# A change to a kernel

A Trainium2 kernel in raw Bass. Each change is traced through the code before it is run; then its result is given, and at the end why.

## The inputs

The reference program's inputs, by name, type and shape:

~~~text
x: float32 [8, 64, 256, 256]
L0_conv_gamma: float32 [1]
L1_conv_z: float32 [1, 256, 33]
L1_conv_Xw1: float32 [33, 64]
L1_conv_Xb1: float32 [64]
L1_conv_Xw2: float32 [64, 64]
L1_conv_Xb2: float32 [64]
L1_conv_Xw3: float32 [64, 64]
L1_conv_Xb3: float32 [64]
L1_conv_Xwo: float32 [64, 64]
L1_conv_Xfreq: float32 [1, 64]
L1_conv_Yw1: float32 [33, 64]
L1_conv_Yb1: float32 [64]
L1_conv_Yw2: float32 [64, 64]
L1_conv_Yb2: float32 [64]
L1_conv_Yw3: float32 [64, 64]
L1_conv_Yb3: float32 [64]
L1_conv_Ywo: float32 [64, 64]
L1_conv_Yfreq: float32 [1, 64]
L1_conv_bias: float32 [64]
L2_conv_v: float32 [2, 1, 1, 256, 256]
L2_conv_conv_w: float32 [2, 64, 64]
L2_conv_tau: float32 [2, 1, 1, 256, 256]
L3_conv_z: float32 [1, 256, 33]
L3_conv_Xw1: float32 [33, 64]
L3_conv_Xb1: float32 [64]
L3_conv_Xw2: float32 [64, 64]
L3_conv_Xb2: float32 [64]
L3_conv_Xw3: float32 [64, 64]
L3_conv_Xb3: float32 [64]
L3_conv_Xwo: float32 [64, 64]
L3_conv_Xfreq: float32 [1, 64]
L3_conv_Yw1: float32 [33, 64]
L3_conv_Yb1: float32 [64]
L3_conv_Yw2: float32 [64, 64]
L3_conv_Yb2: float32 [64]
L3_conv_Yw3: float32 [64, 64]
L3_conv_Yb3: float32 [64]
L3_conv_Ywo: float32 [64, 64]
L3_conv_Yfreq: float32 [1, 64]
L3_conv_bias: float32 [64]
~~~

## The kernel

This version passes the check below.

~~~python
from contextlib import ExitStack
import numpy as np
import concourse.bass as bass
from concourse import mybir
F32 = mybir.dt.float32
F32R = mybir.dt.float32r
BF16 = mybir.dt.bfloat16
ALU = mybir.AluOpType
ACT = mybir.ActivationFunctionType
AX_X = mybir.AxisListType.X
C = 64
N = 256
H = 128
EMB = 33
ORDER = 64
QROW = N + H
CR = 5
ROWS = 4
CHUNKS = N // (2 * ROWS)
GP = 16
GCH = N * N // H // (2 * GP)
LX1, LY1, LX3, LY3 = range(4)
def haar_order(middle):
    left, right = [], []
    for level in range(7, 0, -1):
        first, count = N >> level, N >> level
        left += range(first, first + count // 2)
        right += range(first + count // 2, first + count)
    return left + [0, 1] + right if middle else [0] + left + [1] + right
def haar_signs(order):
    s, logs = np.zeros((N, N), np.float32), np.zeros(N, np.int64)
    for row, coef in enumerate(order):
        level = 8 if coef < 2 else 8 - (int(coef).bit_length() - 1)
        at = 0 if coef < 2 else (coef - (N >> level)) << level
        s[row, at:at + (1 << level)] = 1.0
        if coef:
            s[row, at + (1 << level) // 2:at + (1 << level)] = -1.0
        logs[row] = level
    return s, logs
def quads(eng, count, lags, step, size=4):
    for j in range(size):
        step(0, j, [lag <= j for lag in range(lags + 1)])
    with eng.Fori(1, count) as q:
        for j in range(size):
            step(q, j, [True] * (lags + 1))
    for j in range(lags):
        step(count, j, [lag > j for lag in range(lags + 1)])
def build(nc, x_pix, x_rows, gamma, zt, w1, w23, wo, b123, freq, bias, v, tau, cw, decay, signs_fwd, signs_inv,
          scales, twoeye, fulleye, zeros,
          block_fwd, block_inv, out):
    B = x_pix.shape[0]
    ctx = ExitStack()
    with ctx:
        def sb(name, shape, dt=F32):
            return ctx.enter_context(nc.sbuf_tensor(name, shape, dt))
        def sem(name):
            return ctx.enter_context(nc.semaphore(name))
        filt = nc.dram_tensor("filt", (4, C, QROW), F32, kind="Internal").ap()
        coef = nc.dram_tensor("coef", (C, H, 2 * N), F32, kind="Internal").ap()
        field = sb("field", [128, 2, C, N])
        rows = sb("rows", [128, 2, ROWS, N])
        work = sb("work", [128, 8192])
        pix = work[:, 0:2 * GP * 2 * C].rearrange("p (b j n) -> p b j n", b=2, j=GP)
        o = 0
        def part(shape):
            nonlocal o
            size = int(np.prod(shape))
            view = work[:, o:o + size]
            o += size
            names = "abcd"[:len(shape)]
            return view.rearrange(f"p ({' '.join(names)}) -> p {' '.join(names)}", **dict(zip(names, shape)))
        held = work[:, 4096:6144].rearrange("p (b n) -> p b n", b=2)
        tab_a = part([4, N])
        tab_b = part([4, N])
        img = part([4, 2, N])
        mid = part([2, 2, N])
        res = part([2, 2, N])
        split_a = sb("split_a", [128, 2, 2, N], F32R)
        split_b = sb("split_b", [128, 2, 2, N], F32R)
        s_fwd = sb("s_fwd", [128, 2, H + 2], F32R)
        s_inv = sb("s_inv", [128, 2, N], F32R)
        s_fwd_half = sb("s_fwd_half", [128, H], F32R)
        s_inv_half = sb("s_inv_half", [128, H], F32R)
        v_t = sb("v_t", [128, 2, CHUNKS, 16])
        tau_t = sb("tau_t", [128, 2, CHUNKS, 16])
        sgn = sb("sgn", [128, 2, 1024], BF16)
        mag = sb("mag", [128, 2, 1024])
        pair_sum = sb("pair_sum", [128, 2, 512])
        mix_w = sb("mix_w", [128, 2 * C])
        chan_w = sb("chan_w", [128, 4 * C])
        eye = sb("eye", [128, 128])
        eye2 = sb("eye2", [128, C])
        zero = sb("zero", [128, 2 * C])
        bias1 = sb("bias1", [128, C])
        bias3 = sb("bias3", [128, C])
        gam = sb("gam", [C, 1])
        col = sb("col", [C, 8])
        ps = ctx.enter_context(nc.psum_tensor("ps", [128, 8, 512], F32))
        mag_rows = mag[:].rearrange("p b (r n) -> p b r n", r=ROWS)
        mix_rows = [rows[:, 0], rows[:, 1], mag_rows[:, 0], mag_rows[:, 1]]
        flat = "p a b n -> p (a b n)"
        crows = [split_a[:].rearrange(flat).bitcast(F32), split_b[:].rearrange(flat).bitcast(F32),
                 rows[:, 0].rearrange("p r n -> p (r n)"), rows[:, 1].rearrange("p r n -> p (r n)")]
        spare = pair_sum[:].rearrange("p b n -> p (b n)")
        att_s = spare[:, 0:C]
        rev = spare[0:C, C:2 * C]
        prob = spare[0:C, 2 * C:3 * C]
        mix_2 = spare[0:C, 3 * C:5 * C].rearrange("p (s c) -> p s c", s=2)
        detail_row = spare[0:1, 8 * C:8 * C + N]
        big = field[:].rearrange("p a c n -> p (a c n)")
        f_zt = big[0:EMB, 0:2 * N].rearrange("p (l n) -> p l n", l=2)
        f_w1 = big[0:EMB, 512:512 + 4 * ORDER].rearrange("p (f n) -> p f n", f=4)
        f_w = big[0:ORDER, 1024:1024 + 12 * ORDER].rearrange("p (f n) -> p f n", f=12)
        f_b = big[0:ORDER, 2048:2048 + 12]
        f_q = big[0:ORDER, 2064:2064 + 4]
        f_dec = big[0:C, 2304:2304 + N]
        f_y = big[0:ORDER, 3072:4096]
        f_k = big[0:ORDER, 4096:5120]
        f_h = big[0:ORDER, 5120:6144]
        f_out = big[0:C, 6144:6144 + 4 * QROW].rearrange("p (f n) -> p f n", f=4)
        f_sf = big[:, 8192:8192 + 2 * (H + 2)].rearrange("p (a n) -> p a n", a=2)
        f_si = big[:, 8704:8704 + 2 * N].rearrange("p (a n) -> p a n", a=2)
        f_sc = big[:, 9216:9216 + 1024]
        f_tau = big[:, 10240:10240 + 1024]
        f_bf = big[:, 11264:11264 + H]
        f_bi = big[:, 11392:11392 + H]
        consts_in = sem("consts_in")
        filters_out = sem("filters_out")
        dve_init, pe_init, act_init = sem("dve_init"), sem("pe_init"), sem("act_init")
        pix_in = [sem("pix_in0"), sem("pix_in1")]
        rows_in = [sem(f"rows_in{i}") for i in range(4)]
        crows_in = [sem(f"crows_in{i}") for i in range(4)]
        ftab_in = [sem(f"ftab_in{i}") for i in range(4)]
        itab_in = [sem(f"itab_in{i}") for i in range(4)]
        coef_out = [sem("coef_out0"), sem("coef_out1")]
        y_out = [sem("y_out0"), sem("y_out1")]
        soft_aux = sem("soft_aux")
        gram_chunk, gram_done = sem("gram_chunk"), sem("gram_done")
        att_copied, att_summed, soft_dve, exp_done, mix_2_ready, mix_t, mix_w_ready = (
            sem(n) for n in ("att_copied", "att_summed", "soft_dve", "exp_done", "mix_2_ready", "mix_t",
                             "mix_w_ready"))
        mix_mm, mixed_dve, mixed_act = sem("mix_mm"), sem("mixed_dve"), sem("mixed_act")
        f_img, f_mm1, f_mid, f_mm2, f_x1, f_x1hi, f_x1lo, f_mm3, f_hi, f_lo, f_mm4, f_copied, f_res = (
            sem("f_" + n) for n in ("img", "mm1", "mid", "mm2", "x1", "x1hi", "x1lo", "mm3", "hi", "lo",
                                    "mm4", "copied", "res"))
        c_mm, c_copy, c_scaled, c_abs, c_sign, c_less, c_relu, c_mult, c_pair, c_field = (
            sem("c_" + n) for n in ("mm", "copy", "scaled", "abs", "sign", "less", "relu", "mult", "pair", "field"))
        i_hi, i_lo, i_mm5, i_detail, i_halves, i_mhi, i_mlo, i_mm6, i_img, i_mm7, i_mid, i_mm8, i_res = (
            sem("i_" + n) for n in ("hi", "lo", "mm5", "detail", "halves", "mhi", "mlo", "mm6", "img", "mm7", "mid", "mm8", "res"))
        block = ctx.enter_context(nc.Block())
        def batches(eng, body):
            with eng.Fori(0, B - 1) as b:
                body(b, False)
            body(B - 1, True)
        def banks(d):
            return ps[:, 2 * d:2 * d + 2, :].rearrange("p b n -> p (b n)")
        def window(f, c):
            row = filt[f, bass.ds(c, 1), :]
            return bass.AP(row.tensor, row.offset, [[1, H], [1, N]])
        @block.sync
        def _(sp):
            loads = [(f_zt, zt), (f_w1, w1), (f_w, w23), (f_b, b123), (f_q, freq), (f_dec, decay),
                     (f_sf, signs_fwd), (f_si, signs_inv), (f_sc, scales), (f_tau, tau),
                     (v_t[:].rearrange("p a k i -> p (a k i)"), v), (chan_w[:], cw), (eye2[:], twoeye), (eye[:], fulleye),
                     (zero[:], zeros), (f_w[:, 8:12, :], wo),
                     (bias1[:], bias[0].partition_broadcast(128)), (bias3[:], bias[1].partition_broadcast(128)),
                     (gam[:], gamma.partition_broadcast(C)), (f_bf, block_fwd), (f_bi, block_inv)]
            loads[2] = (f_w[:, 0:8, :], w23)
            for dst, src in loads:
                sp.dma_start(dst, src).then_inc(consts_in, 16)
            def load_pix(gb, j, buf):
                sp.wait_ge(gram_chunk, GCH * gb + j - 1 + CR)
                sp.nop(nofuse=True)
                src = x_pix[bass.ds(gb, 1), bass.ds(j, 1), :, :].rearrange("b g p n -> (b g p) n")
                dst = pix[:, buf].rearrange("p j n -> p (j n)")
                part_n = GP * 2 * C // 2
                for c in range(2):
                    sp.dma_start(dst[:, part_n * c:part_n * c + part_n], src[:, part_n * c:part_n * c + part_n])\
                        .then_inc(pix_in[buf], 16)
            with sp.Fori(0, GCH // 2) as jj:
                for buf in range(2):
                    load_pix(0, 2 * jj + buf, buf)
            sp.wait_ge(dve_init, 100)
            sp.nop(nofuse=True)
            sp.dma_start(filt.rearrange("f c n -> c f n"), f_out).then_inc(filters_out, 16)
            def load_rows(b, k, buf):
                src = x_rows[bass.ds(b, 1), bass.ds(k, 1), :, :].rearrange("b k p n -> (b k p) n")
                sp.dma_start(mix_rows[buf].rearrange("p r w -> p (r w)"), src).then_inc(rows_in[buf], 16)
            def batch(b, last):
                with sp.Fori(1, CHUNKS // 4) as kk:
                    for buf in range(4):
                        k = 4 * kk + buf
                        sp.wait_ge(mix_mm, 32 * b + k - 3 + CR)
                        sp.nop(nofuse=True)
                        load_rows(b, k, buf)
                sp.wait_ge(gram_done, b + 1)
                sp.nop(nofuse=True)
                def fwd(q, j, on):
                    d, n = j, 64 * b + 4 * q + j
                    if on[0]:
                        sp.wait_ge(f_mm2, n - 3 + CR)
                        sp.nop(nofuse=True)
                        sp.dma_start(tab_a[:, d % 4, :], window(LY1, 4 * q + d)).then_inc(ftab_in[d % 4], 16)
                        sp.dma_start(tab_b[:, d % 4, :], window(LX1, 4 * q + d)).then_inc(ftab_in[d % 4], 16)
                quads(sp, 16, 0, fwd)
                for s in coef_out:
                    sp.wait_ge(s, 16 * (32 * b + 32) + 16)
                sp.nop(nofuse=True)
                sp.wait_ge(mix_mm, 32 * b + 32 + CR)
                sp.nop(nofuse=True)
                chunks = coef.rearrange("c (s t) n -> (c s) (t n)", s=2)
                def load_coef(k, buf, freed):
                    sp.wait_ge(c_copy, 64 * b + freed + CR)
                    sp.nop(nofuse=True)
                    sp.dma_start(crows[buf], chunks[:, bass.ds(1024 * k, 1024)]).then_inc(crows_in[buf], 16)
                for k in range(4):
                    load_coef(k, k, 0)
                    if k % 2 and not last:
                        load_pix(b + 1, k // 2, k // 2)
                with sp.Fori(0, CHUNKS // 4 - 1) as kk:
                    for jj in range(4):
                        if jj % 2 and not last:
                            load_pix(b + 1, 2 * kk + jj // 2 + 2, jj // 2)
                        load_coef(4 * kk + jj + 4, jj, 8 * kk + 2 * jj + 2)
                if not last:
                    sp.wait_ge(gram_done, b + 2)
                    sp.nop(nofuse=True)
                    sp.wait_ge(c_copy, 64 * b + 64 + CR)
                    sp.wait_ge(c_pair, 64 * b + 64 + CR)
                    sp.nop(nofuse=True)
                def inv(q, j, on):
                    d, n = j, 64 * b + 4 * q + j
                    if on[0]:
                        sp.wait_ge(i_mm8, n - 3 + CR)
                        sp.nop(nofuse=True)
                        sp.dma_start(tab_a[:, d % 4, :], window(LX3, 4 * q + d)).then_inc(itab_in[d % 4], 16)
                        sp.dma_start(tab_b[:, d % 4, :], window(LY3, 4 * q + d)).then_inc(itab_in[d % 4], 16)
                    if on[4]:
                        sp.wait_ge(i_res, n - 4 + 1 + CR)
                        sp.nop(nofuse=True)
                        dst = out[bass.ds(b, 1), bass.ds(4 * q + j - 4, 1), :, :]
                        sp.dma_start(dst.rearrange("b o (a p) n -> p (b o a) n", p=H), res[:, j % 2, :, :])\
                            .then_inc(y_out[j % 2], 16)
                if not last:
                    for buf in range(4):
                        load_rows(b + 1, buf, buf)
                quads(sp, 16, 4, inv)
            for buf in range(4):
                load_rows(0, buf, buf)
            sp.wait_ge(filters_out, 16)
            sp.nop(nofuse=True)
            batches(sp, batch)
            for s in y_out:
                sp.wait_ge(s, 16 * 32 * B + 16)
        @block.tensor
        def _(pe):
            for s in (gram_chunk, mix_mm, f_mm1, f_mm2, f_mm3, f_mm4, c_mm, c_copy, i_mm5, i_mm6, i_mm7, i_mm8):
                pe.sem_inc(s, CR)
            pe.wait_ge(consts_in, 16 * 21)
            def gram_edge(start):
                return nc.tensor.matmul(ps[:, 7, 0:2 * C], zero[:, :], zero[:, :],
                                        start=start, stop=not start, skip_group_check=True)
            def gram_part(gq, buf, j0, count, first):
                if first:
                    pe.wait_ge(pix_in[buf], 32 * gq + 32)
                for j in range(j0, j0 + count):
                    mm = nc.tensor.matmul(ps[:, 7, 0:2 * C], pix[:, buf, j, :], pix[:, buf, j, :],
                                          start=False, stop=False, skip_group_check=True)
                return mm
            gram_edge(True)
            for layer in range(4):
                if layer:
                    pe.wait_ge(act_init, layer)
                for f in range(4):
                    weights = f_w[:, 4 * (layer - 1) + f, :] if layer else f_w1[:, f, :]
                    points = f_h[:, N * f:N * f + N] if layer else f_zt[:, f // 2, :]
                    mm = nc.tensor.matmul(ps[0:ORDER, f, 0:N], weights, points, start=True, stop=True)
                mm.then_inc(pe_init, 1)
                for g in range(4):
                    gram_part(2 * layer + g // 2, g % 2, 0, GP, True).then_inc(gram_chunk, 1)
            gram_edge(False).then_inc(gram_done, 1)
            def toeplitz(bank, src, tab):
                for half in range(2):
                    o_ps = ps[:, bank, N * half:N * half + N]
                    nc.tensor.matmul(o_ps, src[:, 0, H * half:H * half + H], tab[:, N - 1::-1],
                                     start=True, stop=False)
                    mm = nc.tensor.matmul(o_ps[:, H:N], src[:, 1, H * half:H * half + H], tab[:, N - 1:H - 1:-1],
                                          start=False, stop=True)
                return mm
            def haar_fwd(bank, src):
                for half in range(2):
                    for kh in range(2):
                        o_ps = ps[:, bank, N * half + (H - 2) * kh:N * half + (H - 2) * kh + H + 2]
                        for piece in range(2):
                            mm = nc.tensor.matmul(o_ps, src[:, piece, kh, H * half:H * half + H], s_fwd[:, kh, :],
                                                  start=(kh == 0 and piece == 0), stop=(kh == 1 and piece == 1),
                                                  skip_group_check=True)
                return mm
            def haar_inv(bank, src):
                for half in range(2):
                    for kh in range(2):
                        for piece in range(2):
                            mm = nc.tensor.matmul(ps[:, bank, N * half:N * half + N],
                                                  src[:, piece, kh, H * half:H * half + H], s_inv[:, kh, :],
                                                  start=(kh == 0 and piece == 0), stop=(kh == 1 and piece == 1))
                return mm
            def haar_halves(bank, src, signs):
                for piece in range(2):
                    mm = nc.tensor.matmul(ps[:, bank, :], signs[:, :], src[:, piece].rearrange("p a n -> p (a n)"),
                                          start=(piece == 0), stop=(piece == 1))
                return mm
            def attention(b):
                pe.wait_ge(att_copied, b + 1)
                nc.tensor.matmul(ps[0:C, 6, 0:C], eye2[:, :], att_s[:, :], start=True, stop=True)\
                    .then_inc(att_summed, 1)
                pe.wait_ge(mix_2_ready, b + 1)
                nc.tensor.matmul(ps[:, 6, 0:C], mix_2.rearrange("c s d -> c (s d)"), eye2[0:C, :],
                                 start=True, stop=True).then_inc(mix_t, 1)
            attention(0)
            def batch(b, last):
                pe.wait_ge(mix_w_ready, b + 1)
                pe.wait_ge(dve_init, 101)
                pe.nop(nofuse=True)
                with pe.Fori(0, CHUNKS // 4) as kk:
                    for buf in range(4):
                        k = 4 * kk + buf
                        pe.wait_ge(rows_in[buf], 16 * (8 * b + kk) + 16)
                        pe.wait_ge(mixed_dve, 32 * b + k - 1 + CR)
                        pe.wait_ge(mixed_act, 32 * b + k - 1 + CR)
                        for wh in range(2):
                            o_ps = ps[:, 2 * (buf % 2) + wh, :].rearrange("p (s r c) -> p s r c", s=2, r=ROWS)
                            for r in range(ROWS):
                                mm = nc.tensor.matmul(o_ps[:, :, r, :], mix_rows[buf][:, r, H * wh:H * wh + H],
                                                      mix_w[:, :], start=True, stop=True)
                        mm.then_inc(mix_mm, 1)
                pe.wait_ge(mixed_dve, 32 * b + 32 + CR)
                pe.wait_ge(mixed_act, 32 * b + 32 + CR)
                pe.nop(nofuse=True)
                def fwd(q, j, on):
                    n = 64 * b + 4 * q + j
                    if on[0]:
                        pe.wait_ge(f_img, n + 1 + CR)
                        pe.wait_ge(ftab_in[j % 4], 32 * (16 * b + q) + 32)
                        pe.wait_ge(f_mid, n + CR)
                        toeplitz(0, img[:, j % 4], tab_a[:, j % 4]).then_inc(f_mm1, 1)
                    if on[1]:
                        d = j - 1
                        pe.wait_ge(f_mid, n + CR)
                        pe.wait_ge(f_x1lo, n - 1 - 1 + CR)
                        toeplitz(1 + d % 2, mid[:, d % 2], tab_b[:, d % 4]).then_inc(f_mm2, 1)
                    if on[2]:
                        d = j - 2
                        pe.wait_ge(f_x1hi, n - 1 + CR)
                        pe.wait_ge(f_x1lo, n - 1 + CR)
                        pe.wait_ge(f_lo, n - 2 - 1 + CR)
                        haar_fwd(3 + d % 2, split_a).then_inc(f_mm3, 1)
                    if on[3]:
                        pe.wait_ge(f_hi, n - 2 + CR)
                        pe.wait_ge(f_lo, n - 2 + CR)
                        pe.wait_ge(f_res, n - 3 + CR)
                        haar_halves(5, split_b, s_fwd_half).then_inc(f_mm4, 1)
                quads(pe, 16, 3, fwd)
                pe.wait_ge(f_res, 64 * b + 64 + CR)
                pe.nop(nofuse=True)
                if not last:
                    gram_edge(True)
                def products(u, d):
                    if d % 2 == 0:
                        pe.wait_ge(crows_in[(d // 2) % 4], 16 * (8 * b + u) + 16)
                    src = crows[(d // 2) % 4]
                    pe.wait_ge(c_relu, 64 * b + 8 * u + d - 1 + CR)
                    for a in range(2):
                        o_ps = ps[:, 2 * (d % 2) + a, :].rearrange("p (i c h) -> p i c h", i=2, h=4)
                        for t in range(2):
                            at = 512 * t + N * a + H * (d % 2)
                            mm = nc.tensor.matmul(o_ps[:, :, :, 2 * t:2 * t + 2], src[:, at:at + H], chan_w[:, :],
                                                  start=True, stop=True)
                    mm.then_inc(c_mm, 1)
                def copies(u, d):
                    src = crows[(d // 2) % 4]
                    pe.wait_ge(c_field, 64 * b + 8 * u + d - 1 + CR)
                    for a in range(2):
                        o_ps = ps[:, 4 + d % 2, N * a:N * a + N].rearrange("p (c h) -> p c h", h=4)
                        for t in range(2):
                            at = 512 * t + N * a + H * (d % 2)
                            mm = nc.tensor.transpose(o_ps[:, :, 2 * t:2 * t + 2], src[:, at:at + H], eye[:, :])
                    mm.then_inc(c_copy, 1)
                def shrink(q, j, on):
                    if on[0]:
                        products(q, j)
                        if not last:
                            mm = gram_part(8 * (b + 1) + q, j // 4, GP // 4 * (j % 4), GP // 4, j % 4 == 0)
                            if j % 4 == 3:
                                mm.then_inc(gram_chunk, 1)
                    if on[2]:
                        copies(q - 1 + (j + 6) // 8, (j - 2) % 8)
                quads(pe, 8, 2, shrink, size=8)
                if not last:
                    gram_edge(False).then_inc(gram_done, 1)
                if not last:
                    attention(b + 1)
                pe.wait_ge(c_field, 64 * b + 64 + CR)
                pe.nop(nofuse=True)
                def inv(q, j, on):
                    n = 64 * b + 4 * q + j
                    if on[0]:
                        pe.wait_ge(i_hi, n + 1 + CR)
                        pe.wait_ge(i_lo, n + 1 + CR)
                        pe.wait_ge(i_mlo, n - 1 + CR)
                        haar_inv(j % 2, split_a).then_inc(i_mm5, 1)
                    if on[1]:
                        pe.wait_ge(i_mhi, n + CR)
                        pe.wait_ge(i_mlo, n + CR)
                        pe.wait_ge(i_img, n - 1 + CR)
                        haar_halves(2, split_b, s_inv_half).then_inc(i_mm6, 1)
                    if on[2]:
                        d = j - 2
                        pe.wait_ge(itab_in[d % 4], 32 * (16 * b + q + d // 4) + 32)
                        pe.wait_ge(i_img, n - 1 + CR)
                        pe.wait_ge(i_mid, n - 2 + CR)
                        toeplitz(3, img[:, d % 4], tab_a[:, d % 4]).then_inc(i_mm7, 1)
                    if on[3]:
                        d = j - 3
                        pe.wait_ge(i_mid, n - 2 + CR)
                        pe.wait_ge(i_res, n - 3 - 1 + CR)
                        toeplitz(4 + d % 2, mid[:, d % 2], tab_b[:, d % 4]).then_inc(i_mm8, 1)
                quads(pe, 16, 3, inv)
            batches(pe, batch)
        @block.scalar
        def _(act):
            for s in (mixed_act, f_mid, f_x1hi, f_hi, f_copied, c_abs, c_sign, c_relu, i_hi, i_mhi, i_img, i_mid):
                act.sem_inc(s, CR)
            for s in coef_out + y_out:
                act.sem_inc(s, 16)
            for layer in range(3):
                act.wait_ge(dve_init, 10 * (layer + 1))
                nc.scalar.activation(f_h, f_y, ACT.Sin).then_inc(act_init, 1)
            act.wait_ge(consts_in, 16 * 21)
            nc.scalar.activation(s_fwd[:], f_sf, ACT.Copy).then_inc(act_init, 1)
            nc.scalar.activation(s_inv[:], f_si, ACT.Copy).then_inc(act_init, 1)
            nc.scalar.activation(s_fwd_half[:], f_bf, ACT.Copy).then_inc(act_init, 1)
            nc.scalar.activation(s_inv_half[:], f_bi, ACT.Copy).then_inc(act_init, 1)
            def attention(b):
                act.wait_ge(soft_dve, 3 * b + 3)
                nc.scalar.activation(prob, rev, ACT.Exp, bias=col[:, 2:3], scale=1.0,
                                     accum_out=col[:, 3:4]).then_inc(exp_done, 1)
            attention(0)
            def batch(b, last):
                act.wait_ge(i_lo, 64 * b + CR)
                act.wait_ge(i_hi, 64 * b + CR)
                act.nop(nofuse=True)
                with act.Fori(0, CHUNKS // 2) as kk:
                    for buf in range(2):
                        k = 2 * kk + buf
                        act.wait_ge(mix_mm, 32 * b + k + 1 + CR)
                        src = ps[:, 2 * buf + 1, :].rearrange("p (r c) -> p c r", c=C)
                        nc.scalar.activation(field[:, 1, :, bass.ds(2 * ROWS * k, 2 * ROWS)], src, ACT.Copy)\
                            .then_inc(mixed_act, 1)
                def fwd(q, j, on):
                    n = 64 * b + 4 * q + j
                    if on[4]:
                        act.wait_ge(f_res, n - 4 + 1 + CR)
                        act.nop(nofuse=True)
                        dst = coef[bass.ds(4 * q + j - 4, 1), :, :]
                        act.dma_start(dst.rearrange("o p n -> p (o n)"), res[:, j % 2].rearrange("p a n -> p (a n)"))\
                            .then_inc(coef_out[j % 2], 16)
                    if on[0]:
                        act.wait_ge(f_mm1, n + 1 + CR)
                        act.wait_ge(f_mm2, n - 1 + CR)
                        nc.scalar.activation(mid[:, j % 2], ps[:, 0, :].rearrange("p (a n) -> p a n", a=2),
                                             ACT.Copy).then_inc(f_mid, 1)
                    if on[1]:
                        d = j - 1
                        act.wait_ge(f_x1, n + CR)
                        act.wait_ge(f_mm3, n - 1 + CR)
                        nc.scalar.activation(split_a[:, 0], ps[:, 1 + d % 2, :].rearrange("p (a n) -> p a n", a=2),
                                             ACT.Copy).then_inc(f_x1hi, 1)
                    if on[2]:
                        d = j - 2
                        act.wait_ge(f_mm3, n - 1 + CR)
                        act.wait_ge(f_mm4, n - 2 + CR)
                        nc.scalar.activation(split_b[:, 0], ps[:, 3 + d % 2, :].rearrange("p (a n) -> p a n", a=2),
                                             ACT.Copy).then_inc(f_hi, 1)
                    if on[3]:
                        d = j - 3
                        act.wait_ge(f_mm4, n - 2 + CR)
                        act.wait_ge(coef_out[d % 2], 16 * (32 * b + 2 * q + d // 2) + 16)
                        act.wait_ge(y_out[d % 2], 16 * 32 * b + 16)
                        nc.scalar.activation(res[:, d % 2], ps[:, 5, :].rearrange("p (a n) -> p a n", a=2),
                                             ACT.Copy).then_inc(f_copied, 1)
                quads(act, 16, 4, fwd)
                def shrink(q, j, on):
                    u = 64 * b + 4 * q + j
                    if on[1]:
                        d = (j - 1) % 2
                        act.wait_ge(c_less, u - 1 + 1 + CR)
                        act.wait_ge(c_pair, u - 1 - 1 + CR)
                        nc.scalar.activation(mag[:, d], banks(d), ACT.Relu).then_inc(c_relu, 1)
                    if on[0]:
                        act.wait_ge(c_scaled, u + 1 + CR)
                        nc.scalar.activation(banks(j % 2), held[:, j % 2], ACT.Abs).then_inc(c_abs, 1)
                        act.wait_ge(c_mult, u - 1 + CR)
                        nc.scalar.activation(sgn[:, j % 2], held[:, j % 2], ACT.Sign).then_inc(c_sign, 1)
                quads(act, 16, 1, shrink)
                if not last:
                    attention(b + 1)
                act.wait_ge(c_field, 64 * b + 64 + CR)
                def inv(q, j, on):
                    n = 64 * b + 4 * q + j
                    if on[0]:
                        act.wait_ge(i_mm5, n + CR)
                        act.nop(nofuse=True)
                        nc.scalar.activation(split_a[:, 0],
                                             field[:, :, bass.ds(4 * q + j, 1), :].rearrange("p a o n -> p (a o) n"),
                                             ACT.Copy).then_inc(i_hi, 1)
                    if on[1]:
                        d = j - 1
                        act.wait_ge(i_halves, n + CR)
                        act.wait_ge(i_mm6, n - 1 + CR)
                        nc.scalar.activation(split_b[:, 0], ps[:, d % 2, :].rearrange("p (a n) -> p a n", a=2),
                                             ACT.Copy).then_inc(i_mhi, 1)
                    if on[2]:
                        d = j - 2
                        act.wait_ge(i_mm6, n - 1 + CR)
                        act.wait_ge(i_res, n - 5 + CR)
                        nc.scalar.activation(img[:, d % 4], ps[:, 2, :].rearrange("p (a n) -> p a n", a=2),
                                             ACT.Copy).then_inc(i_img, 1)
                    if on[3]:
                        d = j - 3
                        act.wait_ge(i_mm7, n - 2 + CR)
                        act.wait_ge(i_mm8, n - 4 + CR)
                        nc.scalar.activation(mid[:, d % 2], ps[:, 3, :].rearrange("p (a n) -> p a n", a=2),
                                             ACT.Copy).then_inc(i_mid, 1)
                quads(act, 16, 3, inv)
            batches(act, batch)
        @block.vector
        def _(dve):
            for s in (mixed_dve, f_x1, f_x1lo, f_lo, f_res, c_scaled, c_less, c_field, i_detail, i_halves, i_mlo,
                      i_res):
                dve.sem_inc(s, CR)
            magic = 12582912.0
            turn1, turn2, turn3 = 6.28125, 1.9350051879882812e-03, 3.0199159819567e-07
            pi = 3.1415925
            n_init = 0
            def link(ins, to=None):
                nonlocal n_init
                n_init += 1
                ins.then_inc(dve_init, 1)
                dve.wait_ge(dve_init, n_init)
            dve.wait_ge(consts_in, 16 * 21)
            for layer in range(3):
                dve.wait_ge(pe_init, layer + 1)
                for f in range(4):
                    ins = nc.vector.tensor_scalar(f_y[:, N * f:N * f + N], ps[0:ORDER, f, 0:N],
                                                  f_b[:, 4 * layer + f:4 * layer + f + 1], f_q[:, f:f + 1],
                                                  ALU.add, ALU.mult)
                    link(ins)
                link(nc.vector.tensor_scalar(f_k, f_y, float(1 / (2 * np.pi)), magic, ALU.mult, ALU.add))
                link(nc.vector.tensor_scalar(f_k, f_k, magic, None, ALU.subtract))
                for part_ in (turn1, turn2, turn3):
                    link(nc.vector.scalar_tensor_tensor(out=f_y, in0=f_k, scalar=-part_, in1=f_y,
                                                        op0=ALU.mult, op1=ALU.add))
                link(nc.vector.tensor_scalar(f_y, f_y, pi, -pi, ALU.min, ALU.max))
            link(nc.vector.memset(f_out, 0.0))
            link(nc.vector.memset(mix_w[:], 0.0))
            dve.wait_ge(pe_init, 4)
            for f in range(4):
                scale = 1.0 / (2 * N) if f in (LX1, LX3) else 1.0
                link(nc.vector.scalar_tensor_tensor(out=f_out[:, f, 0:N], in0=ps[0:C, f, 0:N], scalar=scale,
                                                    in1=f_dec, op0=ALU.mult, op1=ALU.mult))
            link(nc.vector.tensor_tensor(tau_t[:].rearrange("p a k i -> p (a k i)"), f_tau, f_sc, ALU.mult))
            dve.sem_inc(dve_init, 100 - n_init)
            dve.sem_inc(dve_init, 1)
            def attention(b):
                dve.wait_ge(gram_done, b + 1)
                for e in range(2):
                    ins = nc.vector.tensor_copy(att_s[C * e:C * e + C, :], ps[C * e:C * e + C, 7, C * e:C * e + C])
                ins.then_inc(att_copied, 1)
                dve.wait_ge(att_summed, b + 1)
                nc.vector.reduce_max(col[:, 0:1], ps[0:C, 6, 0:C], AX_X).then_inc(soft_dve, 1)
                dve.wait_ge(soft_dve, 3 * b + 1)
                nc.vector.tensor_scalar(rev, ps[0:C, 6, 0:C], -1.0, col[:, 0:1], ALU.mult, ALU.add)\
                    .then_inc(soft_dve, 1)
                dve.wait_ge(soft_dve, 3 * b + 2)
                nc.vector.tensor_reduce(col[:, 2:3], rev, AX_X, ALU.max, negate=True).then_inc(soft_dve, 1)
                dve.wait_ge(exp_done, b + 1)
                nc.vector.reciprocal(col[:, 4:5], col[:, 3:4]).then_inc(soft_aux, 1)
                dve.wait_ge(soft_aux, 2 * b + 1)
                nc.vector.tensor_tensor(col[:, 5:6], col[:, 4:5], gam[:], ALU.mult).then_inc(soft_aux, 1)
                dve.wait_ge(soft_aux, 2 * b + 2)
                for s in range(2):
                    ins = nc.vector.scalar_tensor_tensor(out=mix_2[:, s, :], in0=prob, scalar=col[:, 5:6],
                                                         in1=eye2[0:C, :], op0=ALU.mult, op1=ALU.add)
                ins.then_inc(mix_2_ready, 1)
                dve.wait_ge(mix_t, b + 1)
                for s in range(2):
                    ins = nc.vector.tensor_copy(mix_w[C * s:C * s + C, C * s:C * s + C],
                                                ps[C * s:C * s + C, 6, 0:C])
                ins.then_inc(mix_w_ready, 1)
            attention(0)
            def batch(b, last):
                dve.wait_ge(i_lo, 64 * b + CR)
                dve.wait_ge(i_hi, 64 * b + CR)
                dve.nop(nofuse=True)
                with dve.Fori(0, CHUNKS // 2) as kk:
                    for buf in range(2):
                        k = 2 * kk + buf
                        dve.wait_ge(mix_mm, 32 * b + k + 1 + CR)
                        src = ps[:, 2 * buf, :].rearrange("p (r c) -> p c r", c=C)
                        nc.vector.tensor_copy(field[:, 0, :, bass.ds(2 * ROWS * k, 2 * ROWS)], src)\
                            .then_inc(mixed_dve, 1)
                def fwd(q, j, on):
                    n = 64 * b + 4 * q + j
                    if on[1]:
                        d = j - 1
                        bank = ps[:, 1 + d % 2, :].rearrange("p (a n) -> p a n", a=2)
                        dve.wait_ge(f_mm2, n + CR)
                        nc.vector.scalar_tensor_tensor(out=bank, in0=img[:, d % 4],
                                                       scalar=bias1[:, bass.ds(4 * q + d, 1)], in1=bank,
                                                       op0=ALU.mult, op1=ALU.add).then_inc(f_x1, 1)
                        dve.wait_ge(f_x1hi, n + CR)
                        dve.wait_ge(f_mm3, n - 1 + CR)
                        nc.vector.tensor_tensor(split_a[:, 1], bank, split_a[:, 0].bitcast(F32), ALU.subtract)\
                            .then_inc(f_x1lo, 1)
                    if on[2]:
                        d = j - 2
                        bank = ps[:, 3 + d % 2, :].rearrange("p (a n) -> p a n", a=2)
                        dve.wait_ge(f_hi, n - 1 + CR)
                        nc.vector.tensor_tensor(split_b[:, 1], bank, split_b[:, 0].bitcast(F32), ALU.subtract)\
                            .then_inc(f_lo, 1)
                    if on[3]:
                        d = j - 3
                        mean, detail = res[0:1, d % 2, 0, :], res[0:1, d % 2, 1, :]
                        dve.wait_ge(f_copied, n - 2 + CR)
                        nc.vector.tensor_tensor(mean, mean, ps[0:1, 5, N:2 * N], ALU.add)
                        nc.vector.tensor_tensor(detail, ps[0:1, 5, 0:N], detail, ALU.subtract).then_inc(f_res, 1)
                quads(dve, 16, 3, fwd)
                dve.wait_ge(f_img, 64 * b + 64 + CR)
                dve.nop(nofuse=True)
                def shrink(q, j, on):
                    u = 64 * b + 4 * q + j
                    grouped = "p (x c h) -> p x c h"
                    def table(t):
                        at = t[:, j % 2, bass.ds(2 * q + j // 2, 1), :].rearrange("p o (x h) -> p (o x) h", h=4)
                        return at.unsqueeze(2).to_broadcast([128, 4, C, 4])
                    if on[0]:
                        dve.wait_ge(c_mm, u + 1 + CR)
                        dve.wait_ge(c_sign, u - 1 + CR)
                        nc.vector.tensor_tensor(held[:, j % 2].rearrange(grouped, x=4, h=4),
                                                banks(j % 2).rearrange(grouped, x=4, h=4), table(v_t), ALU.mult)\
                            .then_inc(c_scaled, 1)
                    if on[3]:
                        d = j - 3
                        dve.wait_ge(c_pair, u - 3 + 1 + CR)
                        dve.wait_ge(c_copy, u - 3 + 1 + CR)
                        dst = field[:, d % 2].rearrange("p c (a h) -> p a c h", a=2)
                        dst = dst[:, :, :, bass.ds(4 * (2 * q + d // 2), 4)]
                        nc.vector.tensor_tensor(dst, pair_sum[:, d % 2].rearrange("p (a c h) -> p a c h", a=2, h=4),
                                                ps[:, 4 + d % 2, :].rearrange("p (a c h) -> p a c h", a=2, h=4),
                                                ALU.add).then_inc(c_field, 1)
                    if on[0]:
                        less = banks(j % 2).rearrange(grouped, x=4, h=4)
                        dve.wait_ge(c_abs, u + 1 + CR)
                        nc.vector.tensor_tensor(less, less, table(tau_t), ALU.subtract).then_inc(c_less, 1)
                quads(dve, 16, 3, shrink)
                dve.wait_ge(c_field, 64 * b + 64 + CR)
                dve.nop(nofuse=True)
                if not last:
                    attention(b + 1)
                def inv(q, j, on):
                    n = 64 * b + 4 * q + j
                    if on[0]:
                        bank = ps[:, j % 2, :].rearrange("p (a n) -> p a n", a=2)
                        left, right = ps[0:1, j % 2, 0:N], ps[0:1, j % 2, N:2 * N]
                        dve.wait_ge(i_mm5, n + 1 + CR)
                        nc.vector.tensor_copy(detail_row, right).then_inc(i_detail, 1)
                        dve.wait_ge(i_detail, n + 1 + CR)
                        nc.vector.tensor_tensor(right, left, detail_row, ALU.subtract)
                        nc.vector.tensor_tensor(left, left, detail_row, ALU.add).then_inc(i_halves, 1)
                        dve.wait_ge(i_mhi, n + 1 + CR)
                        nc.vector.tensor_tensor(split_b[:, 1], bank, split_b[:, 0].bitcast(F32), ALU.subtract)\
                            .then_inc(i_mlo, 1)
                    if on[3]:
                        d = j - 3
                        bank = ps[:, 4 + d % 2, :].rearrange("p (a n) -> p a n", a=2)
                        dve.wait_ge(i_mm8, n - 2 + CR)
                        dve.wait_ge(y_out[d % 2], 16 * (32 * b + 2 * q + d // 2) + 16)
                        nc.vector.scalar_tensor_tensor(out=res[:, d % 2], in0=img[:, d % 4],
                                                       scalar=bias3[:, bass.ds(4 * q + d, 1)], in1=bank,
                                                       op0=ALU.mult, op1=ALU.add).then_inc(i_res, 1)
                quads(dve, 16, 3, inv)
            batches(dve, batch)
        @block.gpsimd
        def _(pool):
            for s in (f_img, c_mult, c_pair, i_lo):
                pool.sem_inc(s, CR)
            def batch(b, last):
                pool.wait_ge(mixed_dve, 32 * b + 32 + CR)
                pool.wait_ge(mixed_act, 32 * b + 32 + CR)
                pool.wait_ge(gram_done, b + 1)
                pool.nop(nofuse=True)
                def fwd(q, j, on):
                    n = 64 * b + 4 * q + j
                    if on[0]:
                        pool.wait_ge(f_mm1, n - 3 + CR)
                        pool.wait_ge(f_x1, n - 3 + CR)
                        pool.nop(nofuse=True)
                        nc.gpsimd.tensor_copy(img[:, j % 4],
                                              field[:, :, bass.ds(4 * q + j, 1), :].rearrange("p a o n -> p (a o) n"))\
                            .then_inc(f_img, 1)
                quads(pool, 16, 0, fwd)
                def shrink(q, j, on):
                    u = 64 * b + 4 * q + j
                    if on[0]:
                        d = j % 2
                        pool.wait_ge(c_relu, u + 1 + CR)
                        pool.wait_ge(c_sign, u + 1 + CR)
                        nc.gpsimd.tensor_tensor(mag[:, d], mag[:, d], sgn[:, d], ALU.mult).then_inc(c_mult, 1)
                        pool.wait_ge(c_mult, u + 1 + CR)
                        pool.wait_ge(c_field, u - 1 + CR)
                        both = mag[:, d].rearrange("p (a i n) -> p a i n", a=2, i=2)
                        nc.gpsimd.tensor_tensor(pair_sum[:, d].rearrange("p (a n) -> p a n", a=2),
                                                both[:, :, 0, :], both[:, :, 1, :], ALU.add)\
                            .then_inc(c_pair, 1)
                quads(pool, 16, 0, shrink)
                pool.wait_ge(c_field, 64 * b + 64 + CR)
                pool.nop(nofuse=True)
                def inv(q, j, on):
                    n = 64 * b + 4 * q + j
                    if on[0]:
                        src = field[:, :, bass.ds(4 * q + j, 1), :].rearrange("p a o n -> p (a o) n")
                        pool.wait_ge(i_hi, n + 1 + CR)
                        pool.nop(nofuse=True)
                        nc.gpsimd.tensor_tensor(split_a[:, 1], src, split_a[:, 0].bitcast(F32), ALU.subtract)\
                            .then_inc(i_lo, 1)
                quads(pool, 16, 0, inv)
            batches(pool, batch)
FILTERS = ["L1_conv_X", "L1_conv_Y", "L3_conv_X", "L3_conv_Y"]
def layout(inputs):
    a = {k: np.asarray(t) for k, t in inputs.items()}
    order_w, order_h = haar_order(True), haar_order(False)
    signs, logs = haar_signs(order_w)
    x = a["x"]
    nb = x.shape[0]
    arrays = {"x_pix": x.reshape(nb, C, GCH, H, 2 * GP).transpose(0, 2, 3, 4, 1).reshape(nb, GCH, H, 2 * GP * C),
              "x_rows": x.reshape(nb, C, CHUNKS, 2, ROWS * N).transpose(0, 2, 3, 1, 4)
                         .reshape(nb, CHUNKS, 2 * C, ROWS * N),
              "gamma": a["L0_conv_gamma"]}
    arrays["zt"] = np.stack([a[f"L{l}_conv_z"][0, ::-1].T for l in (1, 3)], axis=1)
    arrays["w1"] = np.stack([a[f + "w1"] for f in FILTERS], axis=1)
    arrays["w23"] = np.stack([a[f + w] for w in ("w2", "w3") for f in FILTERS], axis=1)
    arrays["wo"] = np.stack([a[f + "wo"] for f in FILTERS], axis=1)
    arrays["b123"] = np.stack([a[f + w] for w in ("b1", "b2", "b3") for f in FILTERS], axis=1)
    arrays["freq"] = np.stack([a[f + "freq"][0] for f in FILTERS], axis=1)
    arrays["bias"] = np.stack([a["L1_conv_bias"], a["L3_conv_bias"]])
    def per_pixel(t):
        t = t.reshape(2, N, N)[:, order_h][:, :, order_w].reshape(2, 2, 2, CHUNKS, 2, 2, H)
        return np.ascontiguousarray(t.transpose(6, 5, 3, 1, 0, 4, 2)).reshape(H, -1)
    arrays["v"] = per_pixel(a["L2_conv_v"])
    arrays["tau"] = per_pixel(a["L2_conv_tau"])
    cw = a["L2_conv_conv_w"].transpose(2, 0, 1).reshape(C, 2 * C)
    arrays["cw"] = np.zeros((C, 2, 2 * C, 2), np.float32)
    for s in range(2):
        arrays["cw"][:, s, :, s] = cw
    arrays["cw"] = arrays["cw"].reshape(128, 4 * C)
    t = np.linspace(0.0, 1.0, N)[::-1]
    slow, fast = np.log(0.01) / 1.5, np.log(0.01) / 0.3
    arrays["decay"] = np.exp(-t[None, :] * np.abs(np.linspace(slow, fast, C))[:, None]).astype(np.float32)
    fwd = (signs * np.exp2(-logs)[:, None]).astype(np.float32).T
    arrays["signs_fwd"] = np.stack([fwd[0:H, 0:H + 2], fwd[H:N, H - 2:N]], axis=1)
    arrays["signs_inv"] = np.stack([signs[0:H], signs[H:N]], axis=1)
    inverse = np.argsort(order_w)
    norm = np.exp2(-logs / 2.0)[inverse]
    arrays["scales"] = per_pixel(np.broadcast_to((norm[:, None] * norm[None, :]).astype(np.float32), (2, N, N)))
    arrays["twoeye"] = np.concatenate([np.eye(C, dtype=np.float32)] * 2, axis=0)
    arrays["fulleye"] = np.eye(128, dtype=np.float32)
    arrays["zeros"] = np.zeros((128, 2 * C), np.float32)
    halves, half_logs = haar_signs(order_h)
    halves[0] = 1.0
    arrays["block_fwd"] = (halves[0:H, 0:H] * np.exp2(-half_logs[0:H])[:, None]).astype(np.float32).T
    arrays["block_inv"] = halves[0:H, 0:H].reshape(2, C, H).transpose(1, 0, 2).reshape(H, H)
    return {k: np.ascontiguousarray(t) for k, t in arrays.items()}
def kernel(**inputs):
    import concourse.bacc as bacc
    from concourse.bass_utils import run_bass_kernel_spmd
    arrays = layout(inputs)
    nc = bacc.Bacc("TRN2", target_bir_lowering=False, num_devices=1)
    args = [nc.dram_tensor("in_" + k, t.shape, mybir.dt.from_np(t.dtype), kind="ExternalInput").ap()
            for k, t in arrays.items()]
    args.append(nc.dram_tensor("out", inputs["x"].shape, F32, kind="ExternalOutput").ap())
    build(nc, *args)
    r = run_bass_kernel_spmd(nc, [{"in_" + k: t for k, t in arrays.items()}], core_ids=[0])
    return r.results[0]["out"]
~~~

## The check

Each version is built for the chip and then run in the instruction-level simulator with its race detector on. The run must end, and the outputs must be finite and agree with the reference within bounds. A version can fail by a data race, a semaphore race, a deadlock, NaN or inf, wrong values, a read of memory that it has not written, or a refusal by the build. The simulator fills memory that was never written with NaN and refuses most reads of bytes that still belong to an earlier tile.

## Change 1, to the kernel above

~~~diff
--- before.py
+++ after.py
@@ -143,8 +143,9 @@
         f_img, f_mm1, f_mid, f_mm2, f_x1, f_x1hi, f_x1lo, f_mm3, f_hi, f_lo, f_mm4, f_copied, f_res = (
             sem("f_" + n) for n in ("img", "mm1", "mid", "mm2", "x1", "x1hi", "x1lo", "mm3", "hi", "lo",
                                     "mm4", "copied", "res"))
-        c_mm, c_copy, c_scaled, c_abs, c_sign, c_less, c_relu, c_mult, c_pair, c_field = (
-            sem("c_" + n) for n in ("mm", "copy", "scaled", "abs", "sign", "less", "relu", "mult", "pair", "field"))
+        c_mm, c_copy, c_scaled, c_abs, c_sign, c_less, c_last, c_relu, c_mult, c_pair, c_field = (
+            sem("c_" + n) for n in ("mm", "copy", "scaled", "abs", "sign", "less", "last", "relu", "mult", "pair",
+                                      "field"))
         i_hi, i_lo, i_mm5, i_detail, i_halves, i_mhi, i_mlo, i_mm6, i_img, i_mm7, i_mid, i_mm8, i_res = (
             sem("i_" + n) for n in ("hi", "lo", "mm5", "detail", "halves", "mhi", "mlo", "mm6", "img", "mm7", "mid", "mm8", "res"))
         block = ctx.enter_context(nc.Block())
@@ -369,6 +370,7 @@
                         pe.wait_ge(crows_in[(d // 2) % 4], 16 * (8 * b + u) + 16)
                     src = crows[(d // 2) % 4]
                     pe.wait_ge(c_relu, 64 * b + 8 * u + d - 1 + CR)
+                    pe.wait_ge(c_last, 64 * b + 8 * u + d - 1 + CR)
                     for a in range(2):
                         o_ps = ps[:, 2 * (d % 2) + a, :].rearrange("p (i c h) -> p i c h", i=2, h=4)
                         for t in range(2):
@@ -495,11 +497,12 @@
                         d = (j - 1) % 2
                         act.wait_ge(c_less, u - 1 + 1 + CR)
                         act.wait_ge(c_pair, u - 1 - 1 + CR)
-                        nc.scalar.activation(mag[:, d], banks(d), ACT.Relu).then_inc(c_relu, 1)
+                        nc.scalar.activation(mag[:, d, 0:768], banks(d)[:, 0:768], ACT.Relu).then_inc(c_relu, 1)
                     if on[0]:
                         act.wait_ge(c_scaled, u + 1 + CR)
                         nc.scalar.activation(banks(j % 2), held[:, j % 2], ACT.Abs).then_inc(c_abs, 1)
                         act.wait_ge(c_mult, u - 1 + CR)
+                        act.wait_ge(c_last, u - 1 + CR)
                         nc.scalar.activation(sgn[:, j % 2], held[:, j % 2], ACT.Sign).then_inc(c_sign, 1)
                 quads(act, 16, 1, shrink)
                 if not last:
@@ -535,7 +538,7 @@
             batches(act, batch)
         @block.vector
         def _(dve):
-            for s in (mixed_dve, f_x1, f_x1lo, f_lo, f_res, c_scaled, c_less, c_field, i_detail, i_halves, i_mlo,
+            for s in (mixed_dve, f_x1, f_x1lo, f_lo, f_res, c_scaled, c_less, c_last, c_field, i_detail, i_halves, i_mlo,
                       i_res):
                 dve.sem_inc(s, CR)
             magic = 12582912.0
@@ -658,6 +661,14 @@
                         nc.vector.tensor_tensor(dst, pair_sum[:, d % 2].rearrange("p (a c h) -> p a c h", a=2, h=4),
                                                 ps[:, 4 + d % 2, :].rearrange("p (a c h) -> p a c h", a=2, h=4),
                                                 ALU.add).then_inc(c_field, 1)
+                    if on[1]:
+                        d = (j - 1) % 2
+                        dve.wait_ge(c_sign, u - 1 + 1 + CR)
+                        dve.wait_ge(c_less, u - 1 + 1 + CR)
+                        dve.wait_ge(c_pair, u - 1 - 1 + CR)
+                        nc.vector.scalar_tensor_tensor(out=mag[:, d, 768:1024], in0=banks(d)[:, 768:1024], scalar=0.0,
+                                                       in1=sgn[:, d, 768:1024], op0=ALU.max, op1=ALU.mult)\
+                            .then_inc(c_last, 1)
                     if on[0]:
                         less = banks(j % 2).rearrange(grouped, x=4, h=4)
                         dve.wait_ge(c_abs, u + 1 + CR)
@@ -715,7 +726,9 @@
                         d = j % 2
                         pool.wait_ge(c_relu, u + 1 + CR)
                         pool.wait_ge(c_sign, u + 1 + CR)
-                        nc.gpsimd.tensor_tensor(mag[:, d], mag[:, d], sgn[:, d], ALU.mult).then_inc(c_mult, 1)
+                        nc.gpsimd.tensor_tensor(mag[:, d, 0:768], mag[:, d, 0:768], sgn[:, d, 0:768], ALU.mult)\
+                            .then_inc(c_mult, 1)
+                        pool.wait_ge(c_last, u + 1 + CR)
                         pool.wait_ge(c_mult, u + 1 + CR)
                         pool.wait_ge(c_field, u - 1 + CR)
                         both = mag[:, d].rearrange("p (a i n) -> p a i n", a=2, i=2)
~~~

### Trace

1. The hunks in order.
 - Semaphores: `c_last` is added between `c_less` and `c_relu`, with one name added to the tuple.
 - PE `products`: a second wait, on `c_last`, before the writes to PSUM banks 2d and 2d+1.
 - ACT `shrink`: Relu now covers `mag[:, d, 0:768]` from `banks(d)[:, 0:768]`. Sign gains a wait on `c_last`.
 - DVE init: `c_last` joins the `sem_inc(s, CR)` list.
 - DVE `shrink`: a new `scalar_tensor_tensor` at lag 1 reads columns 768:1024 of `banks(d)` and of `sgn`, writes `mag[:, d, 768:1024]` and increments `c_last`.
 - Pool `shrink`: the sign multiply shrinks to 0:768, and a `c_last` wait is placed before the pair add.

2. Names and counts. Ten names became eleven on both sides, in the same order, so `c_relu`, `c_mult` and the rest keep their meaning. `c_last` starts at CR = 5 from DVE. `quads(dve, 16, 3, shrink)` runs `on[1]` for j=1,2,3 in the head, for 60 middle steps, and for j=0 in the tail (lag 1 > 0). That is 3 + 60 + 1 = 64 increments per batch, matching `64 * b`. Only DVE increments it, so no mixed increments can satisfy a wait.

3. Indices of the new instruction, called last(v) with v = u-1. `d = (j - 1) % 2` gives 0 at j=1, 1 at j=2, and (-1)%2 = 1 at j=0, where v is 3 modulo 4. The buffers match Relu's. In the tail, q=16 and j=0 give u=64 and v=63, d=1. The waits there are `c_sign` >= 64+5, `c_less` >= 64+5 and `c_pair` >= 62+5, all reachable.

4. Operands. `banks(d)` is the only PSUM input, while `sgn` is bf16 in SBUF and the output is fp32 in SBUF. Each has 256 columns on 128 partitions. The Trainium skill's VectorE PSUM rule, at most one tensor input from PSUM, is met. max(x,0) times sign equals the former Relu followed by multiply. Values are unchanged, and columns 0:768 plus 768:1024 cover all 1024.

5. Could the added waits close a cycle? DVE step u runs scaled(u), field(u-3), last(u-1), less(u). ACT step u runs relu(u-1), abs(u), sign(u). PE step u runs products(u), copies(u-2).
 - u=0: products(0) needs `c_last` >= 4, with 5 present. scaled(0), abs(0), less(0), sign(0) follow.
 - u=1: products(1) needs >= 5 and passes. scaled(1) runs, then last(0) needs sign(0), an earlier ACT step.
 - u=2: products(2) needs `c_last` >= 6, that is last(0), in DVE step 1.
 - u=30: products(30) needs last(28), in DVE step 29. That step needs products(29), field(26) and sign(28). sign(28) needs mult(26) and last(26), both older.
 - u=63: products needs last(61), DVE step 62.
 Pool pair(v) needs last(v), and field(v) comes two DVE steps after last(v). last(v) needs pair(v-2), which field(v-2) in the same step has already awaited. Every edge goes backward.

6. Is `mag` safe? relu(v) and mult(v) touch 0:768 and last(v) touches 768:1024, so they are disjoint. Both writers wait for pair(v-2), the last reader of that slot. The pair add waits for `c_last` >= u+1+CR and `c_mult` >= u+1+CR, covering both producers. The next batch's `load_rows` into `mag` follows the `c_pair` wait of 64, hence last(63). In the first use, PE's mixing reads of `mag` precede c_mm on PE, which precedes last. Closed by those chains.

7. Is `sgn` safe? last(v) waits sign(v). sign(v+2) waits `c_last` >= v+1+CR, so last(v) has read. The added Sign wait is exactly the missing reader.

8. Is PSUM safe against writers? less(v) precedes last(v) through `c_less`. products(v+2) waits both `c_relu` and `c_last` at v+1+CR, so PE does not overwrite early. At the end, `haar_inv` into bank 0 comes after field 64, which needs pair 64, which needs last 64. DVE's write less(v+1) goes to the other bank pair.

9. Do relu(v) and last(v) meet in one bank? `banks(d)` is banks 2d and 2d+1, 512 fp32 each. Relu's 0:768 is all of bank 2d plus columns 0:256 of bank 2d+1. last's 768:1024 is columns 256:512 of that same bank 2d+1. For v=0 it is bank 1; for v=1, bank 3; all four quadrants. The Trainium skill's PSUM page says ScalarE and VectorE accesses to one bank and quadrant at once raise a collision, reads against reads and disjoint columns included.

10. What orders the two reads? relu(v) waits `c_less` v+1 and `c_pair` v-1. last(v) waits `c_sign` v+1, `c_less` v+1 and `c_pair` v-1. Neither waits for `c_relu` v+1 or `c_last` v+1 of the other. sign(v) comes before relu(v) on ACT, so the sign wait does not cover Relu. DVE's preceding scaled(v+1) needs products(v+1), which needs only relu(v-1). field(v-2) needs pair(v-2), which needs relu(v-2). In the other direction, relu(v) follows only less(v) on DVE. No path exists either way.

11. Can they overlap in time? Take v=30. If Pool is the slow engine, pair(28) releases relu(30) at once, and also releases field(28) on DVE, with last(30) directly behind it. field handles 512 elements, roughly 0.6 to 0.7 µs at 0.96 GHz with overhead. Relu of 768 elements takes 186 + 0.833·768, about 826 ns. last can therefore begin while Relu still reads columns 512:768 of `banks(0)`, bank 1. At v=0 both pair waits are already met, and the scaled(1) pass may keep them apart. Overlap is schedule dependent, but the missing order holds on every trip.

12. Remaining place: the original halves in `inv`, such as i_mhi before i_mlo, order ACT and DVE reads of one bank by a wait. The mixing phase gives ACT the odd banks and DVE the even ones. The new split at 768 is the place where two engines share a bank without such a wait.

13. Weighing: counts, buffers, values and progress all close. The one open item is the unordered ACT and DVE access to bank 2d+1, repeated for 64 steps per batch. The forecast is a PSUM bank conflict reported as a race. The doubt left is whether two reads are flagged.

Verdict before the run: it fails with a data race (chance of passing: 17 in 100).

### Result

The version failed with a data race.

~~~text
PsumBankConflict: PSUM bank conflict (core 0): DVE READ(ps) and the earlier Activation READ(ps) both use PSUM bank 1, partitions 0-31, and nothing orders them: the earlier instruction is Activation instruction #363 and engine DVE is only synchronized with Activation instructions through #362.
Prior Instruction I-3528 : ACT Activation wait:S[c_pair]>=R[Activation_tmp_3285] out=[dt.float32@mag_set:[[2048, 128], [1, 768]]] in=[dt.float32@ps_set:[[4096, 128], [1, 768]], 0, 1, 0] func=ActivationFunctionType.Relu  update:S[c_relu]++1
Current Instruction I-4574 : DVE TensorScalarPtr wait:S[c_pair]>=R[DVE_tmp_4562] out=[dt.float32@mag_set+768:[[2048, 128], [1, 256]]] in=[dt.float32@ps_set+768:[[4096, 128], [1, 256]], 0, dt.bfloat16@sgn_set+768:[[2048, 128], [1, 256]]] op0=AluOpType.max reverse0=False op1=AluOpType.mult reverse1=False apply_transpose=False is_tensor_scalar_addr=False is_scalar_tensor_tensor=True is_tensor_tensor_scan=False negate_second_output=False  update:S[c_last]++1
~~~

## Trying a fix

Steps 9 and 10 found it: Activation #363, Relu on columns 0:768, and DVE I-4574 on 768:1024 share bank 1, partitions 0-31. DVE is synchronized only through #362, likely that trip's Sign. The new DVE read must wait for its own trip's `c_relu`.

~~~diff
--- before.py
+++ after.py
@@ -665,4 +665,5 @@
                         d = (j - 1) % 2
                         dve.wait_ge(c_sign, u - 1 + 1 + CR)
+                        dve.wait_ge(c_relu, u - 1 + 1 + CR)
                         dve.wait_ge(c_less, u - 1 + 1 + CR)
                         dve.wait_ge(c_pair, u - 1 - 1 + CR)
~~~

With v = u-1, relu(v) now completes before last(v) reads the shared bank. Relu needs less(v), from the previous DVE step, and pair(v-2), which the DVE step awaits anyway, so no cycle appears. ACT issues relu(v) before abs(v+1), and less(v+1) follows last(v). Counts reach 64 per batch and only ACT increments `c_relu`. The remaining risk is a second conflict hidden by this one; the other bank pairs and the `mag` and `sgn` reuse look ordered. Chance of passing: 93 in 100.

The patched version passed the check.

The patched version passed, so ordering last(v) behind relu(v) removes the bank conflict, and no second fault showed; it was not run on a chip. The patch cures the fault and keeps the split at column 768. It gives up the overlap of the two reads within a trip: the DVE quarter now always follows that trip's Relu. The code shows no other place to mend.

## Why change 1 failed

Two engines that use one PSUM bank and quadrant must be ordered, even for two reads at disjoint columns. The rule comes from the message and the Trainium skill's PSUM page. In the kernel before the change, one Relu read both banks, and waits ordered it with the DVE instructions that also use them: it follows less(v) through `c_less`, and scaled(v+2) follows it through `c_relu` and `c_mm`.

The PSUM page says colliding reads raise an error and mostly return wrong data. On a chip the failing version's result would be at risk whenever the reads overlap (not run).

The trace in hindsight. Steps 9 and 10 decided it: step 9 put both reads in "bank 2d+1", and step 10 showed that the `c_sign` wait does not cover Relu. Both hold, as do the recounts: 3 + 60 + 1 increments, products(30) needing last(28), and 186 + 0.833·768, about 826 ns. Step 13's doubt "whether two reads are flagged" is settled: they are. The overlap in time described in step 11 remains untested; the checker reported missing order, not a measured overlap.

To carry over. When part of a PSUM read moves to another engine, convert the split column to a bank number (512 fp32 each). If both parts touch one bank and quadrant, look for a wait covering the other engine's exact instruction, even when both only read disjoint columns.
